# A change to a kernel

A Trainium2 kernel in Tile. Each change is traced through the code before it is run; then its result is given, and at the end why.

## The inputs

The reference program's inputs, by name, type and shape:

~~~text
L0_attn_x: float32 [4, 512, 256]
L0_attn_norm1_w: float32 [256]
L0_attn_wq: float32 [256, 128]
L0_attn_wk: float32 [256, 128]
L0_attn_wv: float32 [256, 256]
L0_attn_w_ig: float32 [256, 8]
L0_attn_b_ig: float32 [8]
L0_attn_w_fg: float32 [256, 8]
L0_attn_b_fg: float32 [8]
L0_attn_w_og: float32 [256, 256]
L0_attn_mh_w: float32 [256]
L0_attn_w_out: float32 [256, 256]
L0_attn_norm2_w: float32 [256]
L0_attn_w_gate: float32 [256, 1024]
L0_attn_w_up: float32 [256, 1024]
L0_attn_w_down: float32 [1024, 256]
L0_ffn_Wg: float32 [704, 256]
L0_ffn_Wu: float32 [704, 256]
L0_ffn_Wd: float32 [256, 704]
L0_ffn_Wr: float32 [8, 256]
L0_ffn_Ag: float32 [8, 16, 256]
L0_ffn_Bg: float32 [8, 704, 16]
L0_ffn_Au: float32 [8, 16, 256]
L0_ffn_Bu: float32 [8, 704, 16]
L0_ffn_Ad: float32 [8, 16, 704]
L0_ffn_Bd: float32 [8, 256, 16]
L1_attn_weight_qkv: float32 [768, 256]
L1_attn_weight_out: float32 [256, 256]
L1_ffn_w_gate: float32 [256, 1024]
L1_ffn_w_up: float32 [256, 1024]
L1_ffn_w_down: float32 [1024, 256]
~~~

## The kernel

This version passes the check below. Parts that the changes do not touch are left out, as marked.

~~~python
from contextlib import ExitStack
import concourse.bass as bass
import concourse.tile as tile
from concourse import mybir
from concourse.masks import make_identity
from concourse._compat import with_exitstack
F32 = mybir.dt.float32
AF = mybir.ActivationFunctionType
ALU = mybir.AluOpType
AX = mybir.AxisListType
P = 128
B, S, D = 4, 512, 256
NJ = S // P
KD = D // P
H, DQK, DV = 8, 16, 32
FF, NF = 1024, 1024 // P
DFF = 704
FCH = [(c * P, min(P, DFF - c * P)) for c in range((DFF + P - 1) // P)]
NFC = len(FCH)
E, R, K_TOP = 8, 16, 2
CAP = 15.0
LORA_SCALE = 2.0
AH, ADH = 16, 16
LOWEST = -3.0e38
FAR = 3.0e4
BANKS = 8
AHEAD = 4
@with_exitstack
def layers_kernel(ctx: ExitStack, tc: tile.TileContext, io: dict, out: bass.AP):
    nc = tc.nc
    x_d = io["x"]
    const = ctx.enter_context(tc.tile_pool(name="const", bufs=1))
    wts = ctx.enter_context(tc.tile_pool(name="wts", bufs=1))
    xres = ctx.enter_context(tc.tile_pool(name="xres", bufs=1))
    dram = ctx.enter_context(tc.tile_pool(name="dram", bufs=2, space=bass.MemoryType.DRAM))
    psum = ctx.enter_context(tc.tile_pool(name="psum", bufs=1, space=bass.MemoryType.PSUM))
    count = [0]
    def n_of(ap):
        n = 1
        for m in ap.shape[1:]:
            n *= m
        return n
    class Clock:
        SILU = (AF.Silu,)
        ANY = (AF.Square, AF.Copy, AF.Identity, AF.Abs, AF.Sign, AF.Tanh)
        def __init__(self):
            self.free = dict.fromkeys(("pe", "dve", "act", "pool", "sp", "dma"), 0.8)
            self.spans, self.before, self.rings = {}, {}, {}
            self.banks, self.held = [None] * BANKS, set()
            self.table = self.array = None
            self.stalls = []
        def ring(self, t, key, n):
            names = self.rings.setdefault(key, [])
            names.append(t[:].tensor.name)
            if len(names) > n:
                self.before[names[-1]] = names[-1 - n]
        def bank_free(self, i):
            name = self.banks[i]
            if name is None:
                return 0.0
            spans = self.spans.get(name)
            if name in self.held or not spans or spans[-1][4] == "pe":
                return 1e9
            return max(max(s[2], s[3]) for s in spans)
        def take_bank(self, t):
            i = min(range(BANKS), key=self.bank_free)
            name = t[:].tensor.name
            if self.banks[i] is not None:
                self.before[name] = self.banks[i]
            self.banks[i] = name
        def room(self, n):
            return sorted(self.bank_free(i) for i in range(BANKS))[n - 1]
        def let_go(self, t):
            self.known(t[:].tensor.name).append((0, 1 << 40, 0.0, self.free["pe"], ""))
        def part(self, ap):
            if str(ap.space) != "SB":
                return 0, 1 << 40
            step = ap.ap[0][0]
            lo = ap.offset % step if step else ap.offset
            return lo, lo + 1 + sum(abs(st) * (n - 1) for st, n in ap.ap[1:])
        def known(self, name):
            if name not in self.spans:
                end = 0.0
                if name in self.before:
                    end = max((max(s[2], s[3]) for s in self.known(self.before[name])), default=0.0)
                self.spans[name] = [(0, 1 << 40, end, end, "")]
            return self.spans[name]
        def ready(self, *aps, reads=False, but=None):
            t = 0.0
            for ap in aps:
                lo, hi = self.part(ap)
                for s in self.known(ap.tensor.name):
                    if s[0] < hi and lo < s[1] and s[4] != but:
                        t = max(t, s[2], s[3] if reads else 0.0)
            return t
        def over(self, *aps):
            return self.ready(*aps, reads=True)
        def took(self, kind, op, out, ins, args, start):
            n = max([n_of(out), *(n_of(i) for i in ins)])
            if kind == "pool":
                if ALU.pow in args:
                    return 0.38 + 0.158 * n
                per = {"tensor_tensor": 0.0022, "affine_select": 0.0014}
                return 0.1 + n * per.get(op, 0.001)
            scalars = [i for i in ins if n_of(i) == 1 and n > 1]
            if kind == "act":
                return 0.2 + 0.00083 * n + 0.08 * bool(scalars)
            if op == "tensor_tensor_scan":
                return 0.15 + 0.0025 * n
            if op == "reciprocal":
                return 0.15 + 0.0063 * n
            data = [i for i in ins if i not in scalars]
            here = all(str(i.space) == str(data[0].space) == "SB" for i in data) if data else False
            us = 0.15 + 0.00106 * n + 0.06 * bool(scalars)
            if here and op.startswith("tensor_scalar") or op == "tensor_copy" and here:
                us = 0.15 + 0.0006 * n
            elif here and len(data) > 1 and all(i.dtype == mybir.dt.bfloat16 for i in data):
                us = 0.15 + 0.00053 * n
            if here and (len(data) > 1 or op.startswith("tensor_scalar")) and n > 64:
                us += max(0.0, min(us, self.free["pool"] - start))
            return us
        def issue(self, kind, op, args, kw, us=None, what=None):
            operands = [*args, *kw.values()]
            aps = [o for o in operands if hasattr(o, "tensor") and hasattr(o, "offset")]
            out, ins = aps[0], aps[1:]
            if "out" in kw:
                out = kw["out"]
                ins = [i for i in aps if i is not out]
            shared = [i for i in ins if str(i.space) == bass.MemoryType.PSUM]
            start = max(self.free[kind], self.ready(out, *shared, reads=True, but=kind),
                        self.ready(*ins, but=kind))
            if kind == "pe" and start > self.free["pe"]:
                self.stalls.append((self.free["pe"], start - self.free["pe"], out.tensor.name))
            if kind == "act":
                f = next((o for o in operands if isinstance(o, AF)), None)
# ... lines 136 to 140 left out
            if us is None:
                us = self.took(kind, op, out, ins, operands, start)
            end = self.free[kind] = start + us
            end += 0.2 if kind == "pe" else 0.08
            for ap, w, r in [(out, end, 0.0), *((i, 0.0, end) for i in ins)]:
                lo, hi = self.part(ap)
                name = ap.tensor.name
                spans = self.known(name)
                if w and lo == 0 and len(spans) > 64:
                    spans[:] = [s for s in spans if s[2] > start - 50 or s[3] > start - 50]
                spans.append((lo, hi, w, r, kind))
        def dma(self, out, in_, us, kind="sp"):
            start = max(self.free[kind], self.ready(out, reads=True, but="dma"),
                        self.ready(in_)) + 0.5
            self.free[kind] = start
            self.free["dma"] = max(start, self.free["dma"]) + us
            end = self.free["dma"] + 2.0
            for ap, w, r in ((out, end, 0.0), (in_, 0.0, end)):
                self.known(ap.tensor.name).append((*self.part(ap), w, r, "dma"))
    clock = Clock()
    def new(pool, shape, tag, bufs=None, dtype=F32):
        count[0] += 1
        kw = {} if bufs is None else {"bufs": bufs}
        t = pool.tile(shape, dtype, tag=tag, name=f"{tag}_{count[0]}", **kw)
        clock.ring(t, (id(pool), tag), bufs or (2 if tag in ("xn", "xnT") else 1))
        return t
    def mm_ps(name):
        count[0] += 1
        t = psum.tile([P, 512], F32, tag="mm", bufs=BANKS, name=f"{name}_{count[0]}")
        clock.take_bank(t)
        return t
    class InOrder:
        def __init__(self, engine, kind):
            self.engine, self.kind = engine, kind
        def __getattr__(self, name):
            f = getattr(self.engine, name)
            def run(*args, **kw):
                if self.kind != "pe":
                    clock.issue(self.kind, name, args, kw)
                return tc.keep_in_program_order(f(*args, **kw))
            return run
    pe, dve, act, pool = (InOrder(e, k) for e, k in (
        (nc.tensor, "pe"), (nc.vector, "dve"), (nc.scalar, "act"), (nc.gpsimd, "pool")))
    class Flow:
        def __init__(self):
            self.streams = []
        @property
        def now(self):
            return clock.free["pe"]
        def add(self, gen, wait=0.0, turn=0):
            self.streams.append([self.now + wait, gen, turn])
        def step(self, s):
            t = next(s[1], None)
            if t is None:
                self.streams.remove(s)
            else:
                s[0] = t
        def idle(self, t, why=""):
            if t > self.now:
                clock.stalls.append((self.now, t - self.now, "idle " + why))
                clock.free["pe"] = t
        def soon(self, us=0.5):
            return self.now + us
        def spare(self):
            return max(clock.free["dve"], self.now + 0.2)
        def wait(self, *aps, banks=0, over=False):
            while True:
                t = clock.ready(*aps, reads=over)
                room = clock.room(banks) if banks else 0.0
                if room > 1e8:
                    room = self.soon()
                yield max(t, room)
                if not banks or clock.room(banks) <= self.now:
                    return
        def next(self):
            return min(self.streams, key=lambda s: (max(s[0], self.now), s[2], s[0]), default=None)
        def run(self, main):
            for t in main:
                while True:
                    s = self.next()
                    if s is not None and (s[0] <= self.now or t > self.now and s[0] < t):
                        self.idle(s[0], s[1].__name__)
                        self.step(s)
                    elif t > self.now:
                        self.idle(t, main.__name__)
                    else:
                        break
        def until(self, done):
            while not done():
                s = self.next()
                self.idle(s[0], s[1].__name__)
                self.step(s)
    flow = Flow()
    def mm(out, lhsT, rhs, start, stop, at_once=1, **kw):
        array = (lhsT.shape[0], n_of(lhsT))
        us = 2 * max(0.107, n_of(rhs) * 0.00084) / at_once + 0.1 * (array != clock.array)
        clock.array = array
        clock.issue("pe", "matmul", (out, lhsT, rhs), {}, us)
        pe.matmul(out, lhsT, rhs, start=start, stop=stop, **kw)
    def transpose(out, in_, eye):
        array = (in_.shape[0], n_of(in_))
        us = 0.11 + 0.1 * (array != clock.array)
        clock.array = array
        clock.issue("pe", "transpose", (out, in_, eye), {}, us)
        pe.transpose(out, in_, eye)
    def dma(out, in_, us, by="sp"):
        {"sp": nc.sync, "act": nc.scalar}[by].dma_start(out=out, in_=in_)
        clock.dma(out, in_, us, by)
    def load(t, src, by="sp"):
        dma(t, src, n_of(t) * t.shape[0] * 4 / 0.3e6, by)
        return t
    def weight(name, n, tag=None, width=None, by="sp"):
        d = io[name]
        kk = d.shape[0] // P
        t = new(wts, [P, width or kk * n], tag or name)[:, 0 : kk * n].rearrange(
            "p (k n) -> p k n", n=n)
        return load(t, d.rearrange("(k p) n -> p k n", p=P), by)
    def column(name, by="sp"):
        t = new(const, [P, KD], name)
        return load(t, io[name].rearrange("(k p) -> p k", p=P), by)
    x_sb = []
    def load_x(j):
        t = new(xres, [P, B, D], f"x{j}")
        x_sb.append(t)
        src = x_d[:, j * P : (j + 1) * P, :].rearrange("b p d -> p b d")
        if j:
            load(t, src)
        else:
            for b0, b1 in ((0, 1), (1, 2), (2, 4)):
                if b0 == 2:
                    into_wvg("WrT", D + 2 * H, "sp")
                load(t[:, b0:b1, :], src[:, b0:b1, :])
    V = D + 2 * H + E
    wvg = new(wts, [P, KD, V], "wvg")
    def into_wvg(name, at, by):
        d = io[name]
        load(wvg[:, :, at : at + d.shape[1]], d.rearrange("(k p) n -> p k n", p=P), by)
# ... lines 278 to 305 left out
        for half in range(2):
# ... lines 307 to 314 left out
    for j in range(2, NJ):
        load_x(j)
    ident = new(const, [P, P], "ident")
    make_identity(nc, ident)
    ones = new(const, [P, P], "ones")
    nc.gpsimd.memset(ones, 1.0)
# ... lines 321 to 325 left out
    nc.vector.tensor_reduce(
        parity, ident.rearrange("p (a b c) -> p b a c", a=4, b=2, c=16), AX.XY, ALU.add
    )
    before = new(const, [P, E, E], "before")
# ... lines 330 to 336 left out
    for base, step in ((0, -2 * DQK), (2 * DQK - 1, 2 * DQK)):
        nc.gpsimd.affine_select(
            out=own_pair, in_=own_pair, pattern=[[step, H // 2]], compare_op=ALU.is_ge,
            fill=0.0, base=base, channel_multiplier=1 if step < 0 else -1)
    up_to = new(const, [P, P], "up_to")
    nc.gpsimd.affine_select(
        out=up_to, in_=ones, pattern=[[1, P]], compare_op=ALU.is_ge, fill=0.0, base=0,
        channel_multiplier=-1)
    def inv_sqrt(o, i):
        n = i.shape[1]
        pool.tensor_tensor(out=o, in0=i, in1=mhalf[:, 0:n], op=ALU.pow)
    def layernorm(pool, x, xn, ms=None):
# ... lines 349 to 351 left out
        for b in range(B):
            dve.bn_stats(stats[:, b, :], x[:, b, :])
            dve.bn_aggr(mv[:, b, :], stats[:, b, :])
            yield flow.spare()
        var = mv[:, :, 1]
        dve.tensor_scalar(rstd, var, 1e-5, None, ALU.add)
# ... lines 358 to 368 left out
    def transposed(src, dst, k, scale=None):
        pt = mm_ps("pt")
        for i in range(B):
            transpose(pt[:, i * P : (i + 1) * P], src(i, k), ident)
        if scale is None:
            act.copy(dst[:, k, :], pt)
        else:
            act.mul(dst[:, k, :], pt, scale[:, k : k + 1])
    def project(ps, w, xT, lo, n):
        for k in range(KD):
            mm(ps[0:n, :], w[:, k, lo : lo + n], xT[:, k, :], start=(k == 0), stop=(k == KD - 1))
    HALF = S // 2
    def sides(w, rooms, by):
        v = w.rearrange("p k (q m c) -> p k q m c", m=2, c=P)
        for i in range(len(rooms) // 3):
            q = slice(2 * i, 2 * i + 2)
            a11, a12, a21, a22 = v[:, 0, q, 0, :], v[:, 1, q, 0, :], v[:, 0, q, 1, :], v[:, 1, q, 1, :]
            s1, s2, s4 = rooms[3 * i : 3 * i + 3]
            for o, a, b, op in ((s1, a21, a22, ALU.add), (s2, s1, a11, ALU.subtract),
                                (a21, a11, a21, ALU.subtract), (s4, a12, s2, ALU.subtract)):
                by.tensor_tensor(out=o, in0=a, in1=b, op=op)
        def kept(n):
            return lambda q: rooms[q // 2 * 3 + n][:, q % 2, :]
        return {"a11": lambda q: v[:, 0, q, 0, :], "a12": lambda q: v[:, 1, q, 0, :],
                "a22": lambda q: v[:, 1, q, 1, :], "s3": lambda q: v[:, 0, q, 1, :],
                "s1": kept(0), "s2": kept(1), "s4": kept(2)}
    def other_sides(xT, t, by):
        b11, b12, b21, b22 = (xT[:, k, h * HALF : (h + 1) * HALF] for k in range(2) for h in range(2))
        for n, a, b in ((0, b12, b11), (1, b22, t[:, 0, :]), (2, b22, b12), (3, b21, t[:, 1, :])):
            by.tensor_tensor(out=t[:, n, :], in0=a, in1=b, op=ALU.subtract)
        return {"b11": b11, "b21": b21, "b22": b22,
                **{f"t{n + 1}": t[:, n, :] for n in range(4)}}
    def by_seven(a, b, q0, room, took):
        left, kept = {}, []
        def product(ps, m, n, start=False, stop=False):
            for i in range(2):
                mm(ps[:, i * HALF : (i + 1) * HALF], a[m](q0 + i), b[n], start=start and i == 0,
                   stop=stop and i == 1, skip_group_check=True)
        def copied(ps):
            t = room()
            act.copy(t, ps)
            return t
        def added(ps, t, m, half, free):
            left[ps.tensor.name] += 1
            def rest():
                yield from flow.wait(ps, t)
                dve.tensor_tensor(t, ps, t, ALU.add)
                left[ps.tensor.name] -= 1
                if free:
                    clock.held.discard(ps.tensor.name)
                took(m, half, t.rearrange("p (i n) -> p i n", i=2))
            flow.add(rest(), turn=-1)
        def read(ps):
            while left[ps.tensor.name]:
                yield flow.soon(0.2)
            yield clock.over(ps)
        def first():
            yield from flow.wait(*b.values(), banks=3)
            x, y, z = (mm_ps(n) for n in "xyz")
            for ps in (x, y, z):
                clock.held.add(ps.tensor.name)
                left[ps.tensor.name] = 0
            product(x, "a11", "b11", start=True)
            t1 = copied(x)
            yield 0
            product(y, "s1", "t1", start=True)
            t2 = copied(y)
            yield 0
            product(z, "a12", "b21", start=True, stop=True)
            added(z, t1, 0, 0, True)
            yield from read(x)
            product(x, "s2", "t2")
            t3 = copied(x)
            yield from read(y)
            product(y, "s4", "b22", stop=True)
            added(y, t3, 0, 1, True)
            kept.extend((x, t2))
        def last():
            x, t = kept
            yield from read(x)
            product(x, "s3", "t3")
            added(x, t, 1, 1, False)
            yield from read(x)
            product(x, "a22", "t4", stop=True)
            took(1, 0, x.rearrange("p (i n) -> p i n", i=2))
            clock.held.discard(x.tensor.name)
        return first(), last()
    both = ctx.enter_context(tc.tile_pool(name="both", bufs=2))
    xTs = {}
    def front_rows(j):
        xn = new(both, [P, B, D], "xn")
        yield from layernorm(both, x_sb[j], xn)
        xT = new(both, [P, KD, S], "xnT")
        for k in range(KD):
            yield from flow.wait(xn, banks=1)
            transposed(lambda l, k: xn[:, l, k * P : (k + 1) * P], xT, k)
        yield from flow.wait(xT)
        xTs[j] = xT
    with ExitStack() as l0:
        wk0 = l0.enter_context(tc.tile_pool(name="l0", bufs=1))
        sm = l0.enter_context(tc.tile_pool(name="l0s", bufs=1))
        HB = H * B
        W2 = 2 * (DV + 1)
        def tmp():
            return new(wk0, [P, 512], "tmp", 7)
        def cols_of(i):
            return slice(i * P, (i + 1) * P)
        def by_head(t):
            return t.rearrange("p (h d) -> p h d", h=H)
        carry = {}
        state = new(wk0, [P, B, 2, DV + 1], "state")
# ... lines 480 to 487 left out
        xns, rrs, xnTs, vas, h2Ts, routes, lows = {}, {}, {}, {}, {}, {}, {}
        attended, routed, based, spent, weighed, mixed, added, passed = (
            set(), set(), set(), set(), set(), set(), set(), {-1})
        def front_tiles(j):
            xns[j] = new(both, [P, B, D], "xn")
            rrs[j] = new(sm, [P, 4, B], "rr", 2)
            vas[j] = new(wk0, [P, B, H, DV + 1], "va", 2), new(sm, [P, B, 2 * H], "gz", 2)
            return xns[j], rrs[j], *vas[j], new(both, [P, KD, S], "xnT"), new(sm, [P, B, E], "pr")
        def rms_of(rr, ms, va):
            dve.tensor_tensor(rr[:, 1, :], rr[:, 0, :], rr[:, 0, :], ALU.mult)
            dve.tensor_scalar(rr[:, 2, :], rr[:, 0, :], 0.5, None, ALU.mult)
            dve.tensor_tensor(ms, ms, rr[:, 0, :], ALU.mult)
            dve.tensor_copy(va[:, :, :, DV], rr[:, 0, :].unsqueeze(2).to_broadcast([P, B, H]))
        def values(xnT, b):
            vp = mm_ps("vp")
            for k in range(KD):
                mm(vp[:, 0:V], xnT[:, k, cols_of(b)], wvg[:, k, :], start=(k == 0),
                   stop=(k == KD - 1))
            return vp
        def values_read(vp, b, rr, va, gz):
            dve.scalar_tensor_tensor(
                gz[:, b, :], vp[:, D : D + 2 * H], rr[:, 0, b : b + 1], gate_b, ALU.mult, ALU.add)
            act.mul(va[:, b, :, 0:DV], by_head(vp[:, 0:D]), rr[:, 1, b : b + 1])
        def first_front():
# ... lines 512 to 515 left out
            rstd = new(both, [P, 2, B], "rstd2")
            idle = mm_ps("idle")
            def keep_busy(n):
                for _ in range(n):
                    mm(idle[:, 0:P], ident, ident, start=True, stop=True)
            keep_busy(9)
            def normed(b):
                dve.tensor_scalar(
                    xn[:, b, :], x[:, b, :], mv[:, b, 0:1], rstd[:, 1, b : b + 1], ALU.subtract,
                    ALU.mult)
                pt = mm_ps("pt")
                for k in range(KD):
                    transpose(pt[:, k * P : (k + 1) * P], xn[:, b, k * P : (k + 1) * P], ident)
                act.copy(xnT[:, :, cols_of(b)], pt[:, 0 : KD * P].rearrange(
                    "p (k t) -> p k t", k=KD))
                if b == 0:
                    keep_busy(4)
                    clock.let_go(idle)
            def statistics(b):
                dve.bn_stats(stats[:, b, :], x[:, b, :])
                dve.bn_aggr(mv[:, b, :], stats[:, b, :])
                dve.tensor_scalar(rstd[:, 0, b : b + 1], mv[:, b, 1:2], 1e-5, None, ALU.add)
# ... lines 538 to 549 left out
            normed(1)
            vps.append(values(xnT, 0))
            for b in range(2, B):
                statistics(b)
# ... lines 554 to 570 left out
            def values_of_all():
                rms_of(rr, ms, va)
                for b in range(B):
                    values_read(vps[b], b, rr, va, gz)
# ... lines 575 to 631 left out
        def mlstm(j):
# ... lines 633 to 712 left out
            for s in range(2):
                t = new(wk0, [P, H // 2, S], "ct", 2)
                dma(t, by_parity[s].partition_broadcast(P), 3.0)
                ct.append(t)
            yield from flow.wait(by_row, *([] if last else [at_end]), banks=1)
            t_ps = mm_ps("t_ps")
            transpose(t_ps[:, 0:P], by_row, ident)
# ... lines 720 to 729 left out
                dve.tensor_tensor(dec[:, old_n, :, :], carry["all"], m_col, ALU.subtract)
# ... lines 731 to 742 left out
                dve.tensor_tensor(dec[:, sub_n, :, :], carry["all"], m_all, ALU.subtract)
# ... lines 744 to 755 left out
            def spread_dec(n, b):
                return dec[:, n, :, b : b + 1].to_broadcast([P, H, DV + 1])
# ... lines 758 to 822 left out
            def by_columns(out, lhsT, s, start, stop):
                for b in range(B):
                    for r in range(H // 2):
                        o = out[32 * r : 32 * r + 32, :]
                        mm(o if n_of(o) == P else o[:, cols_of(b)], lhsT(b, r),
                           ct[s][:, r, cols_of(b)], start=start and b == 0,
                           stop=stop and (b == B - 1 or n_of(out) > P), at_once=4,
                           skip_group_check=True)
# ... lines 831 to 857 left out
            for s in range(2):
                yield from flow.wait(ct[s], banks=1 if sums else 2)
                hv = mm_ps("hv")
                by_columns(hv, lambda b, r: va[:, b, 2 * r + s, 0:DV], s, True, True)
# ... lines 862 to 976 left out
                up = mm_ps("up")
# ... lines 978 to 982 left out
            def down():
                for bp in range(0, B, 2):
                    yield from add_down(
                        xb, bp, [(aT[f], bp * P, w_down[:, f, :]) for f in range(NF)])
                added.add(j)
# ... lines 988 to 1016 left out
        def routing_of_all():
            for j in range(NJ):
                yield from routing(j)
        def experts(j):
            T = S // 2
            xnT, xb = xnTs[j], x_sb[j]
            def slots(t):
                return t.rearrange("p (s n) -> p s n", s=K_TOP)
            def here(half):
                return slice(half * T, (half + 1) * T)
# ... lines 1027 to 1045 left out
            def gated(n, ps, to):
                sl = new(wk0, [P, T], "sl", 4)
                act.activation(sl, ps[:, 0:T], AF.Tanh, scale=0.5)
                read[n] = read.get(n, 0) - 1
                def rest():
                    yield from flow.wait(sl)
                    dve.scalar_tensor_tensor(sl, sl, 1.0, ps[:, 0:T], ALU.add, ALU.mult)
                    dve.tensor_tensor(to, ps[:, T:], sl, ALU.mult)
                    read[n] += 1
                flow.add(rest(), turn=-1)
            def unread(n):
                while read[n] < 0:
                    yield flow.soon(0.2)
            rooms, hb, he, dps = {}, {}, {}, {}
            dws, mine = {}, [slice(half * (P // 2), (half + 1) * (P // 2)) for half in range(2)]
            def acc():
                ps = mm_ps("acc")
                clock.held.add(ps[:].tensor.name)
                return ps
            def released(ps):
                clock.held.discard(ps[:].tensor.name)
            def finish(half, t):
# ... lines 1068 to 1074 left out
                yps = [acc() for _ in range(2)]
                def down(half, i, a, w, stop=False, **kw):
                    mm(yps[half][:, i * D : (i + 1) * D], a[:, i * P : (i + 1) * P], w, stop=stop,
                       skip_group_check=True, **{"start": False, **kw})
# ... lines 1079 to 1110 left out
            def freed(n):
                yield from unread(n)
                clock.held.discard(rooms[n].tensor.name)
# ... lines 1114 to 1174 left out
        def main():
# ... lines 1176 to 1188 left out
            flow.until(lambda: NJ - 1 in attended)
            flow.add(front_rows(0))
            yield from mlp(NJ - 1)
        def following(j):
            yield flow.soon(30)
            while j >= 2 and j - 2 not in attended:
                yield flow.soon()
            yield from front(j)
        def attention_of_all():
            for j in range(NJ):
                while j not in xnTs or (j >= 2 and j - 2 not in added):
                    yield flow.soon()
                yield from mlstm(j)
                attended.add(j)
        flow.add(first_front())
        flow.add(routing_of_all())
        flow.add(attention_of_all())
        flow.run(main())
        flow.until(lambda: not flow.streams)
    qkvT = weight("qkvT", 3 * D, "WdT", NFC * D)
    t = new(wts, [P, 4 * DFF], "wguT")
# ... lines 1210 to 1222 left out
    copies = [t[i % 2][:, i // 2 * S : (i // 2 + 1) * S] for i in range(8)]
    def room():
        copies.append(copies.pop(0))
        return copies[-1]
    with ExitStack() as l1:
        wk1 = l1.enter_context(tc.tile_pool(name="l1", bufs=1))
        sm = l1.enter_context(tc.tile_pool(name="l1s", bufs=1))
        outs, gated, halves, written, out_of = {}, {}, {}, set(), set()
        def attend_rows(j, q, k, v):
            sc = new(sm, [P, B, B, AH], "sc", 2)
            pool.memset(sc, LOWEST)
            for l in range(B):
                m = l + 1
                pd = new(wk1, [P, B, D], "pd", 2)
                pool.tensor_tensor(
                    out=pd[:, 0:m, :], in0=k[:, 0:m, :],
# ... lines 1239 to 1244 left out
            by_m = sc.rearrange("p l m h -> p l h m")
            dve.tensor_reduce(st, by_m, AX.X, ALU.max)
            stb = st.unsqueeze(2).to_broadcast([P, B, B, AH])
            dve.tensor_tensor(sc, sc, stb, ALU.subtract)
# ... lines 1249 to 1252 left out
            dve.tensor_tensor(sc, sc, stb, ALU.mult)
            o = new(wk1, [P, B, D], "o", 1)
            for l in range(B):
                m = l + 1
                pd = new(wk1, [P, B, D], "pd", 2)
                pool.tensor_tensor(
                    out=pd[:, 0:m, :].rearrange("p m (h d) -> p (m h) d", d=ADH),
                    in0=v[:, 0:m, :].rearrange("p m (h d) -> p (m h) d", d=ADH),
                    in1=sc[:, l, 0:m, :].rearrange("p m h -> p (m h)").unsqueeze(2).to_broadcast(
                        [P, m * AH, ADH]),
                    op=ALU.mult)
                yield from flow.wait(pd)
                dve.tensor_reduce(
                    o[:, l, :], pd[:, 0:m, :].rearrange("p m c -> p c m"), AX.X, ALU.add)
            while j >= 2 and j - 2 not in out_of:
                yield flow.soon()
            oT = new(wk1, [P, KD, S], "oT", 2)
            for k in range(KD):
                yield from flow.wait(o, banks=1)
                transposed(lambda l, k: o[:, l, k * P : (k + 1) * P], oT, k)
            outs[j] = oT
        def sparsified(j, hs):
            BF = mybir.dt.bfloat16
            def flags(n, tag, bufs=2):
                return new(wk1, [P, n, S], tag, bufs, BF)
            hm = new(wk1, [P, 4, S], "hm", 2)
            for n in range(0, 4, 2):
                yield from flow.wait(hs[:, n : n + 2, :])
                act.activation(hm[:, n : n + 2, :], hs[:, n : n + 2, :], AF.Abs)
            yield from flow.wait(hm)
            c0123 = flags(2, "c0123")
            dve.tensor_tensor(c0123, hm[:, 0:4:2, :], hm[:, 1:4:2, :], ALU.is_ge)
            yield flow.spare()
            c0213 = flags(2, "c0213")
            dve.tensor_tensor(c0213, hm[:, 0:2, :], hm[:, 2:4, :], ALU.is_ge)
            yield flow.spare()
            rest = flags(2, "rest", 1)
            c12, d30 = rest[:, 0, :], rest[:, 1, :]
            dve.tensor_tensor(c12, hm[:, 1, :], hm[:, 2, :], ALU.is_ge)
            dve.tensor_tensor(d30, hm[:, 3, :], hm[:, 0, :], ALU.is_gt)
            yield flow.spare()
            t03, t21 = flags(2, "t03", 1), flags(2, "t21", 1)
            dve.tensor_tensor(t03, c0123, c0213, ALU.add)
            dve.tensor_tensor(
                t21, c0213, rest[:, 0:1, :].to_broadcast([P, 2, S]), ALU.add)
            yield flow.spare()
            keep = new(wk1, [P, 4, S], "keep", 2, BF)
            for n, (t, other, op) in enumerate((
                    (t03[:, 0, :], d30, ALU.is_gt), (t21[:, 1, :], c0123[:, 0, :], ALU.is_gt),
                    (t21[:, 0, :], c0123[:, 1, :], ALU.is_le), (t03[:, 1, :], d30, ALU.is_le))):
                dve.tensor_tensor(keep[:, n, :], t, other, op)
            yield flow.spare()
            for n in range(0, 4, 2):
                dve.tensor_tensor(
                    hs[:, n : n + 2, :], keep[:, n : n + 2, :], hs[:, n : n + 2, :], ALU.mult)
                yield flow.spare()
            halves.setdefault(j, []).append(hs)
        def finish_rows(j):
            xt = x_sb[j]
            while j not in outs:
                yield flow.soon()
            oT = outs[j]
            while len(halves.get(j, ())) < 2 and j < NJ - 1 or j == NJ - 2 and not written:
                yield flow.soon()
            terms = [(oT[:, k, :], aoT[:, k, :]) for k in range(KD)]
            terms += [(a[:, n, :], f_down[:, 4 * i + n, :])
                      for i, a in enumerate(gated[j]) for n in range(4)]
            m = 1 if j == NJ - 1 else 2
            yps = []
            for n0, n1 in ((0, 2), (2, 6), (6, 10)):
                for lp in range(0, B, m):
                    if n0 == 0:
                        yield from flow.wait(banks=1)
                        yps.append(mm_ps("yp"))
                        clock.held.add(yps[-1].tensor.name)
                    while len(halves.get(j, ())) < (n0 + 2) // 4:
                        yield flow.soon()
                    yield from flow.wait(*(t[0] for t in terms[n0:n1]))
                    for l in range(lp, lp + m):
                        yield 0
                        for n in range(n0, n1):
                            mm(yps[lp // m][:, (l - lp) * D : (l - lp + 1) * D],
                               terms[n][0][:, l * P : (l + 1) * P], terms[n][1],
                               start=(n == 0 and l == lp), stop=(n == 9 and l == lp + m - 1),
                               skip_group_check=True)
            out_of.add(j)
            for lp in range(0, B, m):
                yp = yps[lp // m]
                clock.held.discard(yp.tensor.name)
                xv = xt[:, lp : lp + m, :].rearrange("p l d -> p (l d)")
                dve.tensor_tensor(xv, yp[:, 0 : m * D], xv, ALU.add)
                dma(out[lp : lp + m, j * P : (j + 1) * P, :].rearrange("l p d -> p l d"),
                    xt[:, lp : lp + m, :], 1.0)
        def attention_rows(j):
            while j not in xTs:
                yield flow.soon()
            xT = xTs[j]
            q, k, v = (new(wk1, [P, B, D], n, 1) for n in "qkv")
            for l in range(B):
                for name, lo, n in (("qk_ps", 0, 2 * D), ("v_ps", 2 * D, D)):
                    yield from flow.wait(xT, banks=1)
                    ps = mm_ps(name)
                    for kk in range(KD):
                        mm(ps[:, 0:n], xT[:, kk, l * P : (l + 1) * P], qkvT[:, kk, lo : lo + n],
                           start=(kk == 0), stop=(kk == KD - 1))
                    if lo == 0:
                        act.mul(q[:, l, :], ps[:, 0:D], ADH**-0.5)
                        act.copy(k[:, l, :], ps[:, D : 2 * D])
                    else:
                        act.copy(v[:, l, :], ps[:, 0:D])
            yield from attend_rows(j, q, k, v)
        def attention_of_all_rows():
            for j in range(NJ):
                yield from attention_rows(j)
        def rows(j):
            if j + 1 < NJ:
                flow.add(front_rows(j + 1), 10)
            b = other_sides(xTs[j], new(wk1, [P, 4, HALF], "xd", 2), pool if j else dve)
            for f0 in range(0, NF, 4):
                hs = new(wk1, [P, 4, S], "hs", 4)
                gated.setdefault(j, []).append(hs)
                there, done = set(), set()
                def part(m, half, hs=hs):
                    return hs.rearrange("p (i m) n -> p i m n", m=2)[
                        :, :, m, half * HALF : (half + 1) * HALF]
                def gate(m, half, t, part=part, there=there):
                    act.activation(part(m, half), t, AF.Silu)
                    there.add((m, half))
                def up(m, half, t, part=part, there=there, done=done):
                    def rest():
                        h = part(m, half)
                        while (m, half) not in there:
                            yield flow.soon(0.2)
                        yield from flow.wait(h, t)
                        if (m, half) == (1, 0):
                            dve.tensor_tensor(h, t, h, ALU.mult)
                        else:
                            pool.tensor_tensor(out=h, in0=t, in1=h, op=ALU.mult)
                        done.add((m, half))
                    flow.add(rest(), turn=-1)
                def then(hs=hs, done=done):
                    while len(done) < 4:
                        yield flow.soon()
                    yield from sparsified(j, hs)
                for a, took in ((gate_sides, gate), (up_sides, up)):
                    first, last = by_seven(a, b, f0 // 2, room, took)
                    yield from first
                    flow.add(last)
                flow.add(then())
            flow.add(finish_rows(j), turn=1)
        def all_rows():
            for j in range(NJ):
                flow.until(lambda: j in xTs)
                yield from rows(j)
            written.add(NJ - 1)
        flow.add(attention_of_all_rows())
        flow.run(all_rows())
        flow.until(lambda: not flow.streams)
def kernel(**inputs):
    import numpy as np
    import concourse.bacc as bacc
    from concourse.bass_utils import run_bass_kernel_spmd
    a = {k: np.asarray(v) for k, v in inputs.items()}
    att, ffn = "L0_attn_", "L0_ffn_"
    laid = {"x": a[att + "x"]}
    for n in ("norm1_w", "wq", "wk", "wv", "w_ig", "b_ig", "w_fg", "b_fg", "w_og", "mh_w",
              "w_out", "norm2_w", "w_gate", "w_up", "w_down"):
        laid[n] = a[att + n]
    for n in ("Wg", "Wu", "Wd", "Wr"):
        laid[n + "T"] = a[ffn + n].T
    for n in ("Ag", "Au", "Ad"):
        laid[n + "T"] = a[ffn + n].reshape(E * R, -1).T
    for n in ("Bg", "Bu", "Bd"):
        laid[n + "T"] = a[ffn + n].transpose(0, 2, 1).reshape(E * R, -1)
    laid["qkvT"] = a["L1_attn_weight_qkv"].T
    laid["aoT"] = a["L1_attn_weight_out"].T
    for n in ("gate", "up"):
        w = a["L1_ffn_w_" + n].reshape(D, FF // 512, P, 4)
        laid["f_" + n] = w.transpose(0, 1, 3, 2).reshape(D, FF)
    w = a["L1_ffn_w_down"].reshape(FF // 512, P, 4, D)
    laid["f_down"] = w.transpose(0, 2, 1, 3).reshape(FF, D)
    nc = bacc.Bacc("TRN2", target_bir_lowering=False, num_devices=1)
    arrays, io = {}, {}
    for n, v in laid.items():
        v = np.ascontiguousarray(v)
        arrays[f"in_{n}"] = v
        io[n] = nc.dram_tensor(f"in_{n}", v.shape, mybir.dt.from_np(v.dtype), kind="ExternalInput").ap()
    out = nc.dram_tensor("out_0", (B, S, D), F32, kind="ExternalOutput").ap()
    with tile.TileContext(nc) as tc:
        layers_kernel(tc, io, out)
    r = run_bass_kernel_spmd(nc, [arrays], core_ids=[0])
    return r.results[0]["out_0"]
~~~

## The check

Each version is built for the chip and then run in the instruction-level simulator with its race detector on. The run must end, and the outputs must be finite and agree with the reference within bounds. A version can fail by a data race, a semaphore race, a deadlock, NaN or inf, wrong values, a read of memory that it has not written, or a refusal by the build. The simulator fills memory that was never written with NaN and refuses most reads of bytes that still belong to an earlier tile. Tile gives a tile its slot at its first write; tiles of one tag take their slots in the order in which the code first writes them, while other ready work may be reordered; a deadlock over slots is found when the kernel is built. The race detector takes semaphore waits and drains, with what follows from them, as order. Queue order serves between TensorE's matmuls and transposes, except in the row-tile case below; on another engine it does not order a compute instruction's write after an earlier compute instruction's read, whatever the distance. It also counts as data races, when nothing orders them, two engines on one PSUM bank and 32-partition quadrant, reads included; two matmuls from different row tiles of one tiling mode into one bank and quadrant; and two Pool instructions in which different Q7 cores both read or both write the same 16 partitions, the cores being counted from each operand's start partition. A wait on an engine's compute instruction covers its earlier compute instructions. Most reads of SBUF or PSUM bytes last written under another tensor's name are refused, padding included.

## Change 1, to the kernel above

~~~diff
--- before.py
+++ after.py
@@ -25,6 +25,7 @@
 FAR = 3.0e4
 BANKS = 8
 AHEAD = 4
+LITTLE = 1.0
 @with_exitstack
 def layers_kernel(ctx: ExitStack, tc: tile.TileContext, io: dict, out: bass.AP):
     nc = tc.nc
@@ -203,6 +204,11 @@
             return self.now + us
         def spare(self):
             return max(clock.free["dve"], self.now + 0.2)
+        def unhurried(self):
+            while True:
+                yield max(clock.free["dve"] - LITTLE, self.now + 0.1)
+                if clock.free["dve"] <= self.now + LITTLE:
+                    return
         def wait(self, *aps, banks=0, over=False):
             while True:
                 t = clock.ready(*aps, reads=over)
@@ -398,61 +404,68 @@
             by.tensor_tensor(out=t[:, n, :], in0=a, in1=b, op=ALU.subtract)
         return {"b11": b11, "b21": b21, "b22": b22,
                 **{f"t{n + 1}": t[:, n, :] for n in range(4)}}
-    def by_seven(a, b, q0, room, took):
-        left, kept = {}, []
-        def product(ps, m, n, start=False, stop=False):
-            for i in range(2):
-                mm(ps[:, i * HALF : (i + 1) * HALF], a[m](q0 + i), b[n], start=start and i == 0,
-                   stop=stop and i == 1, skip_group_check=True)
-        def copied(ps):
-            t = room()
-            act.copy(t, ps)
-            return t
-        def added(ps, t, m, half, free):
-            left[ps.tensor.name] += 1
-            def rest():
-                yield from flow.wait(ps, t)
-                dve.tensor_tensor(t, ps, t, ALU.add)
-                left[ps.tensor.name] -= 1
-                if free:
-                    clock.held.discard(ps.tensor.name)
-                took(m, half, t.rearrange("p (i n) -> p i n", i=2))
-            flow.add(rest(), turn=-1)
-        def read(ps):
-            while left[ps.tensor.name]:
-                yield flow.soon(0.2)
-            yield clock.over(ps)
-        def first():
-            yield from flow.wait(*b.values(), banks=3)
-            x, y, z = (mm_ps(n) for n in "xyz")
-            for ps in (x, y, z):
-                clock.held.add(ps.tensor.name)
-                left[ps.tensor.name] = 0
-            product(x, "a11", "b11", start=True)
-            t1 = copied(x)
-            yield 0
-            product(y, "s1", "t1", start=True)
-            t2 = copied(y)
-            yield 0
-            product(z, "a12", "b21", start=True, stop=True)
-            added(z, t1, 0, 0, True)
-            yield from read(x)
-            product(x, "s2", "t2")
-            t3 = copied(x)
-            yield from read(y)
-            product(y, "s4", "b22", stop=True)
-            added(y, t3, 0, 1, True)
-            kept.extend((x, t2))
-        def last():
-            x, t = kept
-            yield from read(x)
-            product(x, "s3", "t3")
-            added(x, t, 1, 1, False)
-            yield from read(x)
-            product(x, "a22", "t4", stop=True)
-            took(1, 0, x.rearrange("p (i n) -> p i n", i=2))
-            clock.held.discard(x.tensor.name)
-        return first(), last()
+    class Sevens:
+        def __init__(self, room):
+            self.room, self.z, self.users = room, mm_ps("z"), 0
+            clock.held.add(self.z.tensor.name)
+        def pairs(self, a, b, q0, took):
+            z, left, kept = self.z, {}, []
+            def product(ps, m, n, start=False, stop=False):
+                for i in range(2):
+                    mm(ps[:, i * HALF : (i + 1) * HALF], a[m](q0 + i), b[n],
+                       start=start and i == 0, stop=stop and i == 1, skip_group_check=True)
+            def copied(ps):
+                t = self.room()
+                act.copy(t, ps)
+                return t
+            def added(ps, t, m, half):
+                left[ps.tensor.name] = True
+                def rest():
+                    yield from flow.wait(ps, t)
+                    dve.tensor_tensor(t, ps, t, ALU.add)
+                    del left[ps.tensor.name]
+                    if m == 0:
+                        clock.held.discard(ps.tensor.name)
+                    took(m, half, t, lambda: None)
+                flow.add(rest(), turn=-2)
+            def read(ps):
+                while ps.tensor.name in left:
+                    yield flow.soon(0.2)
+                yield clock.over(ps)
+            def free_z():
+                self.users -= 1
+            def first():
+                yield from flow.wait(*b.values(), banks=2)
+                x, y = (mm_ps(n) for n in "xy")
+                for ps in (x, y):
+                    clock.held.add(ps.tensor.name)
+                product(x, "a11", "b11", start=True)
+                while self.users:
+                    yield flow.soon(0.2)
+                self.users += 1
+                act.copy(z, x)
+                yield 0
+                product(y, "s1", "t1", start=True)
+                t2 = copied(y)
+                yield from read(x)
+                product(x, "s2", "t2")
+                t3 = copied(x)
+                yield clock.ready(z)
+                product(z, "a12", "b21", stop=True)
+                took(0, 0, z, free_z)
+                yield from read(y)
+                product(y, "s4", "b22", stop=True)
+                added(y, t3, 0, 1)
+                kept.extend((x, t2))
+            def last():
+                x, t = kept
+                yield from read(x)
+                product(x, "s3", "t3")
+                added(x, t, 1, 1)
+                yield from read(x)
+                product(x, "a22", "t4", stop=True)
+                took(1, 0, x, lambda: clock.held.discard(x.tensor.name))
+            return first(), last()
     both = ctx.enter_context(tc.tile_pool(name="both", bufs=2))
     xTs = {}
     def front_rows(j):
@@ -1282,30 +1295,30 @@
             yield from flow.wait(hm)
             c0123 = flags(2, "c0123")
             dve.tensor_tensor(c0123, hm[:, 0:4:2, :], hm[:, 1:4:2, :], ALU.is_ge)
-            yield flow.spare()
+            yield from flow.unhurried()
             c0213 = flags(2, "c0213")
             dve.tensor_tensor(c0213, hm[:, 0:2, :], hm[:, 2:4, :], ALU.is_ge)
-            yield flow.spare()
+            yield from flow.unhurried()
             rest = flags(2, "rest", 1)
             c12, d30 = rest[:, 0, :], rest[:, 1, :]
             dve.tensor_tensor(c12, hm[:, 1, :], hm[:, 2, :], ALU.is_ge)
             dve.tensor_tensor(d30, hm[:, 3, :], hm[:, 0, :], ALU.is_gt)
-            yield flow.spare()
+            yield from flow.unhurried()
             t03, t21 = flags(2, "t03", 1), flags(2, "t21", 1)
             dve.tensor_tensor(t03, c0123, c0213, ALU.add)
             dve.tensor_tensor(
                 t21, c0213, rest[:, 0:1, :].to_broadcast([P, 2, S]), ALU.add)
-            yield flow.spare()
+            yield from flow.unhurried()
             keep = new(wk1, [P, 4, S], "keep", 2, BF)
             for n, (t, other, op) in enumerate((
                     (t03[:, 0, :], d30, ALU.is_gt), (t21[:, 1, :], c0123[:, 0, :], ALU.is_gt),
                     (t21[:, 0, :], c0123[:, 1, :], ALU.is_le), (t03[:, 1, :], d30, ALU.is_le))):
                 dve.tensor_tensor(keep[:, n, :], t, other, op)
-            yield flow.spare()
+            yield from flow.unhurried()
             for n in range(0, 4, 2):
                 dve.tensor_tensor(
                     hs[:, n : n + 2, :], keep[:, n : n + 2, :], hs[:, n : n + 2, :], ALU.mult)
-                yield flow.spare()
+                yield from flow.unhurried()
             halves.setdefault(j, []).append(hs)
         def finish_rows(j):
             xt = x_sb[j]
@@ -1364,10 +1377,18 @@
         def attention_of_all_rows():
             for j in range(NJ):
                 yield from attention_rows(j)
+        bs = {}
+        sevens = Sevens(room)
+        mm(sevens.z, ident, xTs[0][:, 0, :], start=True, stop=True)
+        def room_of_sides():
+            return new(wk1, [P, 4, HALF], "xd", 2)
+        def following_rows(j):
+            yield from front_rows(j)
+            bs[j] = other_sides(xTs[j], room_of_sides(), pool)
         def rows(j):
             if j + 1 < NJ:
-                flow.add(front_rows(j + 1), 10)
-            b = other_sides(xTs[j], new(wk1, [P, 4, HALF], "xd", 2), pool if j else dve)
+                flow.add(following_rows(j + 1), 3)
+            b = bs[j]
             for f0 in range(0, NF, 4):
                 hs = new(wk1, [P, 4, S], "hs", 4)
                 gated.setdefault(j, []).append(hs)
@@ -1375,38 +1396,43 @@
                 def part(m, half, hs=hs):
                     return hs.rearrange("p (i m) n -> p i m n", m=2)[
                         :, :, m, half * HALF : (half + 1) * HALF]
-                def gate(m, half, t, part=part, there=there):
-                    act.activation(part(m, half), t, AF.Silu)
+                def gate(m, half, t, free, part=part, there=there):
+                    act.activation(part(m, half), t.rearrange("p (i n) -> p i n", i=2), AF.Silu)
                     there.add((m, half))
-                def up(m, half, t, part=part, there=there, done=done):
+                    free()
+                def up(m, half, t, free, part=part, there=there, done=done):
                     def rest():
                         h = part(m, half)
                         while (m, half) not in there:
                             yield flow.soon(0.2)
                         yield from flow.wait(h, t)
-                        if (m, half) == (1, 0):
-                            dve.tensor_tensor(h, t, h, ALU.mult)
+                        u = t.rearrange("p (i n) -> p i n", i=2)
+                        if half:
+                            pool.tensor_tensor(out=h, in0=u, in1=h, op=ALU.mult)
                         else:
-                            pool.tensor_tensor(out=h, in0=t, in1=h, op=ALU.mult)
+                            dve.tensor_tensor(h, u, h, ALU.mult)
                         done.add((m, half))
-                    flow.add(rest(), turn=-1)
+                        free()
+                    flow.add(rest(), turn=-2)
                 def then(hs=hs, done=done):
                     while len(done) < 4:
                         yield flow.soon()
                     yield from sparsified(j, hs)
                 for a, took in ((gate_sides, gate), (up_sides, up)):
-                    first, last = by_seven(a, b, f0 // 2, room, took)
+                    first, last = sevens.pairs(a, b, f0 // 2, took)
                     yield from first
                     flow.add(last)
-                flow.add(then())
+                flow.add(then(), turn=-1)
             flow.add(finish_rows(j), turn=1)
         def all_rows():
+            bs[0] = other_sides(xTs[0], room_of_sides(), dve)
             for j in range(NJ):
-                flow.until(lambda: j in xTs)
+                while j not in bs:
+                    yield flow.soon(0.2)
                 yield from rows(j)
             written.add(NJ - 1)
+        flow.add(all_rows())
         flow.add(attention_of_all_rows())
-        flow.run(all_rows())
         flow.until(lambda: not flow.streams)
 def kernel(**inputs):
     import numpy as np
~~~

### Trace

1. Hunks in order.
 - `LITTLE = 1.0` and `Flow.unhurried`: how a stream paces itself against the modelled DVE time.
 - `by_seven` becomes `Sevens`: one lasting PSUM tile `z` (tag "mm", 8 slots), two banks `x`, `y` per call instead of three, and two `room()` copies instead of three. `act.copy(z, x)` seeds `z`.
 - `sparsified`: the yields change; tags "c0123", "rest", "t03", "keep" do not.
 - `bs`, `sevens`, one starting matmul into `z`, `following_rows`, and "xd" tiles made earlier.
 - `gate`/`up` take `free` and rearrange `t` themselves; the engine is chosen by `half`.
 - `all_rows` becomes a stream; `then` gets turn -1.

2. Is the seed in `z` added to, or overwritten? `act.copy(z, x)` writes PSUM from ScalarE, then `product(z, "a12", "b21", stop=True)` runs with `start=False`. The Trainium skill's PSUM page says that ScalarE writes neither set nor clear the written-bits, and that a matmul without the first flag adds only where the bit is set. The bits come from `mm(sevens.z, ident, xTs[0][:, 0, :], start=True, stop=True)`: `ident` is [128,128] and the moving operand [128,512], so all four quadrants and all 512 columns are set. No later matmul into `z` has `start=True`. A start elsewhere clears only its own 2 KiB bank, and `z` keeps its bank because every call accesses it again. All trips, the first and the sixteenth, add. This line closes the question.

3. Is `xTs[0]` written before that matmul? `flow.add(front_rows(0))` stands in `main`, and `flow.until(lambda: not flow.streams)` drains it before `l1` opens. `front_rows` ends with `xTs[j] = xT`. Yes.

4. Arithmetic. `x` = a11·b11; `z` = x + a12·b21, block (0,0). `y` = s1·t1, copied to `t2`. `x` += s2·t2, copied to `t3`; `y` += s4·b22, and `y + t3` is (0,1). In `last`, `x` += s3·t3, and `x + t` is (1,1); then `x` += a22·t4 is (1,0). These are the sums of the removed code, with the SBUF copy of the first product replaced by the seed.

5. Can `z` be reseeded too early? `while self.users` precedes `act.copy(z, x)`. For the gate, `took(0, 0, z, free_z)` emits the Silu and then `free()`. For up, `free()` comes after `dve.tensor_tensor(h, u, h, ALU.mult)`. So the next copy is emitted after the read, and Tile records the write-after-read on `z`, including the case where both sides are ScalarE. The matmul follows the copy as a tracked write. One bank with PE, ACT and DVE is thus serialised by Tile's same-bank rule. Up's consumer needs `(0, 0) in there`, which the preceding gate has already added, so `users` returns to 0.

6. Operand legality. `if half: pool...`: half 1 is always a `room()` slice in SBUF, (0,1) or (1,1). Half 0 is `z` or `x` in PSUM and goes to DVE with one PSUM input. Pool touches no PSUM. `t.rearrange("p (i n) -> p i n", i=2)` splits 512 into 2 × 256, matching `part`.

7. Bank release. `y` leaves `held` in `rest` where `m == 0`. `x` leaves through the lambda after its consumer. `left` is per call. A middle trip holds `z`, the current `x`, `y`, and the previous `x`: four banks; `finish_rows` with m=2 adds two, leaving two. At the end, `finish_rows(3)` holds four, `finish_rows(2)` two, `z` one: seven of eight. New banks are taken after `flow.wait(..., banks=2)` or `banks=1`, which refuses a held bank or one last accessed by PE. `mm_ps("z")` takes its bank after the drain. No cycle over banks shows.

8. Room reuse. `copies` has eight slices; two per call means reuse after four calls, where three meant fewer than three calls. An emitted read is tracked; the danger would be an overwrite emitted before a read. The distance grew, so this is safer than before.

9. "xd", bufs 2. `bs[j+1]` is written from `following_rows(j + 1)`, into the slot of `xd(j-1)`. Its last readers are `product(x, "s3", "t3")` and `product(x, "a22", "t4")` in the last stream of rows j-1. That stream is ready a few µs after rows j begins. The Pool writes come after 3 µs, a layernorm of four blocks and eight transposes. The margin is by schedule, and looks ample. For j=0 both slots are fresh. `while j not in bs` orders the consumer.

10. "xnT", bufs 2. `front_rows(2)` reuses the slot of `xT(0)`. Last readers: rows 0's `first` parts, all emitted, and `attention_rows(0)`, whose sixteen projections take about 10 µs of PE against some 25 µs of products in rows 0, both at turn 0. Emitted in time. `xT(3)` over `xT(1)` is similar, after `attend_rows(0)` (body partly left out).

11. "rest" and "t03" have one slot: would two `sparsified` streams interleave and block DVE? One stream has about 10 µs of DVE work. Two `hs` finish a gate and an up call apart, at least 12 µs of products, plus attention and output work. Turn -1 puts the older stream ahead of turn 0. `unhurried` delays by at least 0.1 µs each time, and longer while DVE is over 1 µs behind. Overlap is unlikely, though only the modelled clock prevents it.

12. "hs", bufs 4. Rows 2 overwrite `hs` of rows 0, so `finish_rows(0)` should be emitted first. It has turn 1, now below `all_rows` at turn 0, and needs `outs[0]` and both halves. Rows yield for future times at each `read(x)` and `read(y)`, and a waiting stream loses to a ready one, so the finish fills those gaps throughout rows 1. The printed lines show no hard guard; a slot deadlock here is possible, not shown.

13. Weighing. No wrong sum, unwritten read, illegal operand or unordered access was found. The riskiest new access is the accumulate onto ScalarE's seed in `z`, closed by the starting matmul with `start=True` over the whole bank. What remains is a slot deadlock from the altered stream order ("hs" first, then "rest"), which modelled times make unlikely. The forecast is a pass.

Verdict before the run: it passes the check (chance of passing: 75 in 100).

### Result

The version deadlocked.

~~~text
DeadlockException: Deadlock detected!
Tile hs_943_4475 (needed by I-4536, InstActivation from kernel.py::181) is waiting for a slot of tag 'hs' of pool 'l1' (bufs=4); all of that tag's slots are held by hs_851_4000, hs_869_4108, hs_901_4240, hs_929_4402.
Tile v_ps_962_4571 (needed by I-4572, InstMatmult from kernel.py::181) is waiting for a slot of tag 'mm' of pool 'psum' (bufs=8); all of that tag's slots are held by qk_ps_961_4563, v_ps_958_4544, x_944_4476, x_959_4554, y_960_4555, yp_916_4338, yp_917_4345, z_823_3888.
If the tiles on a line above must be live at the same time, raise bufs= for their tag or give some of them another tag.
  line 1467, in kernel: with tile.TileContext(nc) as tc:
~~~

## Trying a fix

Step 12 found it: hs_943 is rows 2's first "hs"; all four slots are held, while finish_rows(0), owning yp_916 and yp_917, still owes reads, queued behind v_ps_962's matmul. Guard before front_rows for "xnT" and "xd" too; step 11's single slots need ordered streams.

~~~diff
--- before.py
+++ after.py
@@ -1384,4 +1384,6 @@
             return new(wk1, [P, 4, HALF], "xd", 2)
         def following_rows(j):
+            while j >= 2 and j - 2 not in out_of:
+                yield flow.soon()
             yield from front_rows(j)
             bs[j] = other_sides(xTs[j], room_of_sides(), pool)
@@ -1415,6 +1417,6 @@
                         free()
                     flow.add(rest(), turn=-2)
-                def then(hs=hs, done=done):
-                    while len(done) < 4:
+                def then(hs=hs, done=done, f0=f0):
+                    while len(done) < 4 or sum(map(len, halves.values())) < 2 * j + f0 // 4:
                         yield flow.soon()
                     yield from sparsified(j, hs)
~~~

bs[j] now follows out_of gaining j - 2, hence every finish matmul, projection and product of that row, so reused "hs", "xnT" and "xd" slots have their readers emitted. The count in then admits one sparsified stream at a time. finish_rows(1) never waits for rows 3, so no cycle among the guards shows. Delayed streams shift the modelled order, and a bank deadlock or fault hidden behind this one remains the main risk; a pass is likelier. Chance of passing: 80 in 100.

The patched version passed the check.

The run confirms that both hunks together pass the check; neither was run alone, and the patched version was not run on a chip. "hs_943 is rows 2's first" is false: it is the second, counted from `z_823`. By the code, the guard removes the deadlock but orders more than `hs` needs, giving up overlap of `front_rows(2)` and `front_rows(3)` with the finish two rows earlier. `room()` still reuses slices without a wait for reads not yet emitted.

## Why change 1 failed

The rule, from the message and the check: a tile takes its slot at its first write, and an ordered engine stalls there. After `z_823` the code names an `xd` and then the first `hs` of rows 0. That `hs` is absent from the held list, so its slot had already passed to the first of rows 2. The slot in dispute is that of the second of rows 0, whose last reads are the group `(6, 10)` of `finish_rows(0)`. ScalarE stalls at I-4536, so its later copies out of banks such as `v_ps_958` and `qk_ps_961` do not run; TensorE then stalls at I-4572 for a bank, and the reads that would free the `hs` slot stand behind it on TensorE.

What protected these reads before was `flow.run(all_rows())`: at each yield of rows it first stepped every stream with `s[0] <= self.now`, whatever its turn. With `flow.add(all_rows())`, `Flow.next` ranks ready streams by turn, and rows at turn 0 pass `finish_rows` at turn 1, including at its `yield 0`.

The repair reaches rows through `bs`: `out_of.add(j)` follows the last of those matmuls, and `all_rows` waits for `j in bs`.

On a chip. The build stops while the instructions are being ordered, so no program exists and nothing reaches a chip.

The trace in hindsight. Step 12 found the right tag and even wrote "The printed lines show no hard guard", but relied on "the finish fills those gaps throughout rows 1". That assumed enough gaps. `finish_rows` yields before each `l`, with turn 1, and loses each time a stream of a lower turn is ready; `attention_of_all_rows` competes for the same gaps. The step noted the turn, "now below `all_rows`", but did not weigh that the removed `flow.run` let ready streams go first whatever their turn.

It also left unchecked whether the clock would hold rows back. `known` takes its end from the spans already issued for `before`, so reads not yet issued by `finish_rows` count for nothing and the slot looks free.

Step 7 missed that `flow.wait(..., banks=1)` asks only the modelled clock whether a bank is free, and the clock did not know of the stalled ScalarE. Its "No cycle over banks shows" is false once ScalarE is stalled by `hs`.

Step 11's doubt over `rest` and `t03` is not in the message. The condition on `halves` in `then` makes the `sparsified` streams of the patched version run one after another and so closes that doubt too, but no run isolates it. The guard ahead of `front_rows` likewise replaces the margins by schedule of steps 9 and 10 with order in the code; no run showed a fault in either.

To carry over. When a main generator becomes one stream among others with a better turn than the stream that issues a tile's last reads, look for a wait in the code that puts those reads before the write that reuses the slot. A modelled clock that sees only issued reads is no such wait.
